# A change to a kernel

A Trainium2 kernel in raw Bass. Each change is traced through the code before it is run; then its result is given, and at the end why.

## The inputs

The reference program's inputs, by name, type and shape:

~~~text
L0_attn_hidden_states: float32 [4, 1024, 256]
L0_attn_Wq: float32 [256, 256]
L0_attn_bq: float32 [256]
L0_attn_Wk: float32 [256, 256]
L0_attn_bk: float32 [256]
L0_attn_Wv: float32 [256, 256]
L0_attn_bv: float32 [256]
L0_attn_Wo: float32 [256, 256]
L0_attn_bo: float32 [256]
L0_attn_emb_rel_k: float32 [1, 9, 16]
L0_attn_emb_rel_v: float32 [1, 9, 16]
L0_ffn_gate_w: float32 [256, 8]
L0_ffn_gate_b: float32 [8]
L0_ffn_w1: float32 [8, 256, 1024]
L0_ffn_w3: float32 [8, 256, 1024]
L0_ffn_w2: float32 [8, 1024, 256]
~~~

## The kernel

This version passes the check below. Parts that the changes do not touch are left out, as marked.

~~~python
import concourse.bass as bass
from concourse import mybir
from contextlib import ExitStack
F32 = mybir.dt.float32
BF16 = mybir.dt.bfloat16
F16 = mybir.dt.float16
ALU = mybir.AluOpType
ACT = mybir.ActivationFunctionType
AX = mybir.AxisListType
P = 128
NB, L, E = 4, 1024, 256
H, D = 16, 16
T = NB * L
NT = T // P
TB = L // P
KC = E // P
CH = 512
NC = T // CH
CT = CH // P
W = 4
NM = 2 * W + 1
HG = 4
NG = NB * H // HG
# ... lines 24 to 27 left out
X = 8
F = 1024
FC = F // P
TS = 2 * P
XE = E + 4
NS = 2 * T // TS + X - 1
N_ZERO = NS * TS // P // 6
# ... lines 35 to 40 left out
def after(eng, sem, value):
    if not (isinstance(value, int) and value <= 0):
        eng.wait_ge(sem, value)
def scratch(nc):
    def dram(name, shape, dt):
        return nc.dram_tensor(name, shape, dt, kind="Internal").ap()
    return dict(
# ... lines 48 to 51 left out
        vx=dram("vx_rows", [T, H * VW], F32),
        sq=dram("q_stack", [NB, H // HG, HG, ROWS, L], BF16),
        sk=dram("k_stack", [NB, H // HG, HG, ROWS, L], BF16),
        xs=dram("slot_rows", [NS * TS, XE], F32),
        moe=dram("expert_sums", [T + P, E], F32),
    )
def norm_and_project(nc, c, dr, x, Wq, bq, Wk, bk, Wv, bv, rel_k, gate_w, gate_b, band, dst, meta, spare, table, iota_e, slot_expert):
    with ExitStack() as ctx:
        def sb(name, shape, dt=F32):
            return ctx.enter_context(nc.sbuf_tensor("a_" + name, shape, dt))
# ... lines 62 to 70 left out
        relk = sb("relk", [P, NM])
        hmask = sb("hmask", [P, 8])
        rk = sb("rk", [P, NM, 8])
# ... lines 74 to 86 left out
        vx = sb("vx", [P, CT, H, VW])
# ... lines 88 to 104 left out
        RELW = NM * H
# ... lines 106 to 114 left out
        with nc.Block() as block:
            @block.sync
            def _(sp):
# ... lines 118 to 123 left out
                sp.dma_start(bvb[:], bv.rearrange("(o e) -> o e", o=1).broadcast_to([P, E])).then_inc(w_in, 16)
# ... lines 125 to 128 left out
                sp.dma_start(gb[:], gate_b.rearrange("(o e) -> o e", o=1).broadcast_to([P, X])).then_inc(w_in, 16)
                sp.wait_ge(const_ok, 1)
                for a in (dr["k"], dr["v"]):
                    for r in (0, W + T):
                        sp.dma_start(a[r:r + W, :], zpad[:]).then_inc(st_pad, 16)
                def put_xn(n):
                    sp.wait_ge(xn_ok, n + 1)
                    sp.dma_start(rows_view(dr["xn"])[n], xn[:]).then_inc(st_xn, 16)
                    if not isinstance(n, int) or n + 1 < NC:
                        sp.dma_start(xt[:], x_v[n + 1]).then_inc(x_in, 16)
                def put_part(n, b, u, p):
                    sp.wait_ge(part_ok[p], n + 1)
                    for a, (stack, (j0, j1, step)) in enumerate(((dr["sq"], Q_PLACES[p]), (dr["sk"], K_PLACES[p]))):
                        count = len(range(j0, j1, step))
                        for k in range(KC):
# ... lines 144 to 146 left out
                            sp.dma_start(rows[:, j0:j1:step, :], src.broadcast_to([P, count, CH])).then_inc(st_part[p], 16)
                def chunk(n, u, b):
# ... lines 149 to 151 left out
                    sp.dma_start(rows_view(dr["v"], W)[n], vrow[:]).then_inc(st_v, 16)
                    sp.dma_start(rows_view(dr["vx"])[n], vx[:].rearrange("p i h v -> p i (h v)")).then_inc(st_v, 16)
                    sp.wait_ge(krow_ok, n + 1)
                    sp.dma_start(rows_view(dr["q"])[n], qrow[:]).then_inc(st_rows, 16)
                    sp.dma_start(rows_view(dr["k"], W)[n], krow[:]).then_inc(st_rows, 16)
# ... lines 157 to 170 left out
            def _(pool):
# ... lines 172 to 184 left out
                nc.gpsimd.tensor_tensor(rk[:], relk[:].rearrange("p (m o) -> p m o", o=1).broadcast_to([P, NM, 8]),
                                        hmask[:].rearrange("p (o h) -> p o h", o=1).broadcast_to([P, NM, 8]),
                                        ALU.mult).then_inc(const_ok, 1)
            @block.vector
            def _(dve):
                def normed(n):
# ... lines 191 to 198 left out
                    nc.vector.tensor_tensor(mv[:, 0, :], st[:, :, 1], st[:, :, 4], ALU.add)
                    nc.vector.tensor_tensor(mv[:, 1, :], st[:, :, 1], st[:, :, 4], ALU.subtract)
                    link(nc.vector.tensor_tensor(mv[:, 2, :], st[:, :, 2], st[:, :, 5], ALU.add), 2)
                    nc.vector.tensor_scalar(mv[:, 0, :], mv[:, 0, :], 0.5, None, ALU.mult)
                    nc.vector.tensor_scalar(mv[:, 2, :], mv[:, 2, :], 1.0 / E, EPS, ALU.mult, ALU.add)
                    link(nc.vector.scalar_tensor_tensor(out=mv[:, 1, :], in0=mv[:, 1, :], scalar=0.25, in1=mv[:, 1, :],
                                                        op0=ALU.mult, op1=ALU.mult), 3)
                    nc.vector.tensor_tensor(std[:], mv[:, 1, :], mv[:, 2, :], ALU.add).then_inc(var_ok, 1)
                    dve.wait_ge(std_ok, n + 1)
                    link(nc.vector.reciprocal(rstd[:], std[:]), 4)
                    after(dve, tp_ok, n)
                    after(dve, st_xn, 16 * n)
# ... lines 211 to 214 left out
                def values(n):
                    dve.wait_ge(v_ok, n + 1)
                    after(dve, st_v, 32 * n)
                    for u in range(2):
                        src = pv[:, u, :].rearrange("p (i e) -> p i e", i=2)
                        b = bvb[:].rearrange("p (o e) -> p o e", o=1).broadcast_to([P, 2, E])
                        nc.vector.tensor_tensor(vrow[:, 2 * u:2 * u + 2, :], src, b, ALU.add)
                        for i in range(2):
                            last = nc.vector.tensor_tensor(
                                vx[:, 2 * u + i, :, 0:D], src[:, i, :].rearrange("p (h d) -> p h d", d=D),
                                bvb[:].rearrange("p (h d) -> p h d", d=D), ALU.add)
                    last.then_inc(v_out, 1)
                def relative(n):
                    dve.wait_ge(rel_ok, n + 1)
                    for i in range(CT):
                        o = (i % 2) * RG
                        nc.vector.tensor_tensor(logits[:, n * CT + i, :], pv[:, i // 2, o + RELW:o + RG], gb[:], ALU.add)
                        src = pv[:, i // 2, o:o + RELW].rearrange("p (c m h) -> p c m h", c=2, m=NM)
                        for k in range(KC):
                            last = nc.vector.tensor_tensor(
                                band[:, n * CT + i, :, k * 8:(k + 1) * 8], src[:, k, :, :],
                                c["edge"][:, n * CT + i, :].rearrange("p (m o) -> p m o", o=1).broadcast_to([P, NM, 8]),
                                ALU.add)
                    last.then_inc(rel_out, 1)
                def chunk(n, u, b):
# ... lines 240 to 243 left out
                    after(dve, part_ok[2], n)
# ... lines 245 to 247 left out
                    after(dve, st_part[2], 16 * 2 * KC * n)
# ... lines 249 to 254 left out
            def _(act):
# ... lines 256 to 263 left out
                def chunk(n, u, b):
                    more = not isinstance(n, int) or n + 1 < NC
                    if more:
                        root(n + 1)
                    act.wait_ge(qk_ok, n + 1)
                    after(act, rest_ok, n)
# ... lines 270 to 275 left out
                    after(act, st_part[0], 16 * 2 * KC * n)
                    nc.scalar.copy(part[0][:], qkT[:]).then_inc(part_ok[0], 1)
                    if more:
                        keep_normed(n + 1, 1 - u)
                    act.wait_ge(rows_ok, n + 1)
                    after(act, st_rows, 32 * n)
# ... lines 282 to 290 left out
                    after(act, part_ok[2], n)
                    after(act, st_part[1], 16 * 2 * KC * n)
# ... lines 293 to 300 left out
            def _(pe):
                def columns(n):
                    pe.wait_ge(xn_ok, n + 1)
                    after(pe, xnT_ok, n)
# ... lines 305 to 308 left out
                def chunk(n, u, b):
                    pe.wait_ge(xnT_ok, n + 1)
                    for a in range(2 * KC):
                        m = a % KC
                        if m == 0:
                            after(pe, (qrow_ok, krow_ok)[a // KC], n)
# ... lines 315 to 317 left out
                    last.then_inc(qk_ok, 1)
                    after(pe, rel_out, n)
                    for i in range(CT):
                        for k in range(KC):
                            last = nc.tensor.matmul(pv[:, i // 2, (i % 2) * E:(i % 2 + 1) * E], xnT[:, u, k, i * P:(i + 1) * P],
                                                    w["v"][:, k, :], start=(k == 0), stop=(k == KC - 1))
                    last.then_inc(v_ok, 1)
                    if not isinstance(n, int) or n + 1 < NC:
                        columns(n + 1)
                    pe.wait_ge(qkT_ok, n + 1)
                    for a in range(2):
                        for i in range(CT):
                            for k in range(KC):
                                o = (i % 2) * E + k * P
                                last = nc.tensor.transpose(pqk[:, 2 * a + i // 2, o:o + P],
                                                           qkT[:, a * KC + k, i * P:(i + 1) * P], c["ident"][:])
                    last.then_inc(rows_ok, 1)
                    pe.wait_ge(v_out, n + 1)
                    for i in range(CT):
                        for k in range(KC):
                            o = (i % 2) * RG + k * NM * 8
                            last = nc.tensor.matmul(pv[:, i // 2, o:o + NM * 8], qkT[:, k, i * P:(i + 1) * P],
                                                    rk[:].rearrange("p m h -> p (m h)"), start=True, stop=True)
                        o = (i % 2) * RG + RELW
                        for k in range(KC):
                            last = nc.tensor.matmul(pv[:, i // 2, o:o + X], xnT[:, u, k, i * P:(i + 1) * P], gw[:, k, :],
                                                    start=(k == 0), stop=(k == KC - 1))
                    last.then_inc(rel_ok, 1)
                columns(0)
                pe.wait_ge(w_in, 16 * N_LOAD)
                pe.wait_ge(const_ok, 7)
                chunks(pe, chunk)
            route(nc, block, ctx, logits, rel_out, pT, dst, meta, spare, table, iota_e, slot_expert)
def attention(nc, c, dr, band, bmax, neg, oa, dst, meta, spare, w1, w3, wsum):
    XS = 2 * TB * HG
    PIECES, FOLDS = 2, 4
    HF = XS // X
    MLEAD = 9
    QUOTA = 52
    X1 = TB * HG
    B1, B2, BP = 2, 3, 4
    with ExitStack() as ctx:
        def sb(name, shape, dt=F32):
            return ctx.enter_context(nc.sbuf_tensor("t_" + name, shape, dt))
        def ps(name, shape, dt=F32):
            return ctx.enter_context(nc.psum_tensor("t_" + name, shape, dt))
        def sem(name):
            return ctx.enter_context(nc.semaphore("t_" + name))
        def sems(name):
            return [sem(f"{name}{i}") for i in range(2)]
        q1 = sb("q1", [P, 2, HG, L], BF16)
        k1 = sb("k1", [P, 2, HG, L], BF16)
        q2 = sb("q2", [P, 2, HG, L], BF16)
        k2 = sb("k2", [P, 2, HG, L], BF16)
        vx = sb("vx", [P, 2, TB, HG * VW])
        pr = sb("pr", [P, BP, HG, CH])
        mx = sb("mx", [P, HG, TB])
        seen = sb("seen", [P, 2, L], BF16)
        mb = sb("mb", [P, HG, TB])
        mparts = sb("mparts", [P, 4, HG, TB], BF16)
        mt = sb("mt", [2 * HG * TB, P], BF16)
        ot = sb("ot", [P, CH])
        zero = sb("zero", [P, 1, XE])
        xn = sb("xn", [P, 2, CT, XE])
        qw = sb("qw", [P, 2, E])
        kw = sb("kw", [P, 2, NM * E])
        dot = sb("dot", [P, 2, NM * H])
        xn_in, sent, zero_ok, zero_out = sems("xn_in"), sems("sent"), sem("zero_ok"), sem("zero_out")
        sums_out, meta_ok = sem("sums_out"), sem("meta_ok")
        win_early, win_in = sems("win_early"), sems("win_in")
        mul_ok, sum_ok, band_ok, bmax_ok = sem("mul_ok"), sem("sum_ok"), sem("band_ok"), sem("bmax_ok")
        fold_ok = sem("fold_ok")
        s1 = ps("s1", [P, B1, L])
        s2 = ps("s2", [P, B2, CH])
        po = ps("po", [P, CH])
        in1, in2, vin, ones_ok = sems("in1_"), sems("in2_"), sems("vin"), sem("ones_ok")
        zeros_ok, wsum_ok, wsum_in = sem("zeros_ok"), sem("wsum_ok"), sems("wsum_in")
        s1_ok, mx_ok, chain, mparts_ok, mt_ps_ok, mt_ok, m_in = (
            sem("s1_ok"), sem("mx_ok"), sem("chain"), sem("mparts_ok"), sem("mt_ps_ok"), sem("mt_ok"), sem("m_in"))
        s2_ok, exp_ok, pv_ok, ot_ok, otT_ok, oa_ok = (
            sem("s2_ok"), sem("exp_ok"), sem("pv_ok"), sem("ot_ok"), sem("otT_ok"), sem("oa_ok"))
        sq = dr["sq"].rearrange("b g h r c -> (b g) r h c")
        sk = dr["sk"].rearrange("b g h r c -> (b g) r h c")
        vd = dr["vx"].rearrange("(b i p) (g v) -> b g p i v", p=P, i=TB, v=HG * VW)
        def turn(u, n):
            return (u * XS + n) % B2
        def freed(g, u, n):
            return g * XS + n - 2 + (1 if u == 0 and n < 2 else 0)
        def value_turn(k):
            half, i = k // TB, k % TB
            return half * TB * HG + max((12, 13, 14)[i] if i < 3 else 0, HG * (i + 1) + 2)
        def far_pieces(tile, half):
            a, b = max(tile * P - W, half * CH), min(tile * P + P + W, half * CH + CH)
            return [(a - half * CH, b - a, a - (tile * P - W))] if a < b else []
        def load_window(eng, t, u, came):
            eng.dma_start(qw[:, u, :], q_v[t]).then_inc(came[u], 16)
            eng.dma_start(kw[:, u, :], bass.AP(k_v[t].tensor, k_v[t].offset, [[E, P], [1, NM * E]])).then_inc(came[u], 16)
        q_v = dr["q"].rearrange("(n p) e -> n p e", p=P)
        k_v = dr["k"][0:T, :].rearrange("(n p) e -> n p e", p=P)
        with nc.Block() as block:
            @block.sync
            def _(sp):
                def load1(g, u):
                    for dst, src in ((q1, sq), (k1, sk)):
                        sp.dma_start(dst[0:ROWS, u], src[g]).then_inc(in1[u], 16)
                def load2(g, b, gg, u):
                    for dst, src in ((q2, sq), (k2, sk)):
                        sp.dma_start(dst[0:ROWS, u], src[g]).then_inc(in2[u], 16)
                    sp.dma_start(vx[:, u], vd[b, gg]).then_inc(vin[u], 16)
                def maximum(g, u):
                    sp.wait_ge(mt_ok, g + 1)
                    for j in range(MROWS):
                        sp.dma_start(q2[ROWS + j:ROWS + j + 1, u].rearrange("o h (i t) -> o (h i) t", t=P),
                                     mt[j * HG * TB:(j + 1) * HG * TB, :]).then_inc(m_in, 16)
                zeros = dr["xs"].rearrange("(z r p) e -> z p r e", p=P, r=6)
                load1(0, 0)
                load_window(sp, 0, 0, win_early)
# ... lines 435 to 462 stand in the diff
                step(10, 3, 0, 0)
                step(11, 3, 1, 1)
                step(12, 3, 2, 0)
                step(13, 3, 3, 1, more1=False)
                step(14, 0, 0, 0, more1=False, more2=False)
                sp.wait_ge(sums_out, 16)
            @block.gpsimd
            def _(pool):
                for u in range(2):
                    nc.gpsimd.memset(k2[ROWS:ROWS + MROWS, u], 1.0).then_inc(ones_ok, 1)
                pool.wait_ge(ones_ok, 2)
                nc.gpsimd.memset(zero[:], 0.0).then_inc(zero_ok, 1)
                pool.wait_ge(zero_ok, 1)
                nc.gpsimd.tensor_copy(zero[:, 0, E:E + 1], spare[:]).then_inc(zero_ok, 1)
                xn_v = dr["xn"].rearrange("(c i p) e -> c p i e", p=P, i=CT)
                def window_products(t, u, k, more=True):
                    if t < TB + 2:
                        pool.wait_ge(win_early[u], 32 * (k + 1))
                    else:
                        pool.wait_ge(win_in[u], 32 * (k + 1 - (TB + 2) // 2))
                    held = kw[:, u, :].rearrange("p (m e) -> p m e", m=NM)
                    nc.gpsimd.tensor_tensor(held, held, qw[:, u:u + 1, :].broadcast_to([P, NM, E]), ALU.mult).then_inc(mul_ok, 1)
                    terms = kw[:, u, :].rearrange("p (q d) -> p q d", d=D)
                    pool.wait_ge(mul_ok, t + 1)
                    for f in range(FOLDS):
                        w = D >> (f + 1)
                        if f < FOLDS - 1:
                            nc.gpsimd.tensor_tensor(terms[:, :, 0:w], terms[:, :, 0:w], terms[:, :, w:2 * w],
                                                    ALU.add).then_inc(fold_ok, 1)
                            pool.wait_ge(fold_ok, (FOLDS - 1) * t + f + 1)
                        else:
                            after(pool, band_ok, t - 1)
                            nc.gpsimd.tensor_tensor(dot[:, u, :].rearrange("p (q o) -> p q o", o=1), terms[:, :, 0:w],
                                                    terms[:, :, w:2 * w], ALU.add).then_inc(sum_ok, 1)
                    if more:
                        pool.wait_ge(sum_ok, t + 1)
                        load_window(pool, t + 2, u, win_in)
                def load_rows(m):
                    after(pool, sent[m % 2], 2 * CT * 16 * (m // 2))
                    pool.dma_start(xn[:, m % 2, :, 0:E], xn_v[m]).then_inc(xn_in[m % 2], 16)
                    nc.gpsimd.tensor_copy(xn[:, m % 2, :, E:XE], meta[:, m * CT:(m + 1) * CT, :]).then_inc(meta_ok, 1)
                def send(t):
                    m = t // CT
                    if t == 0:
                        pool.wait_ge(zero_out, 16 * N_ZERO)
                    if t % CT == 0:
                        if 1 < m + 1 < NC:
                            load_rows(m + 1)
                        pool.wait_ge(xn_in[m % 2], 16 * (m // 2 + 1))
                        pool.wait_ge(meta_ok, m + 1)
                    for k in range(2):
                        nc.gpsimd.indirect_dma_start(
                            out=dr["xs"], out_offset=bass.IndirectOffsetOnAxis(ap=dst[:, t, k:k + 1], axis=0),
                            in_=xn[:, m % 2, t % CT, :], in_offset=None).then_inc(sent[m % 2], 16)
                load_rows(0)
                load_rows(1)
                for t in range(NT):
                    window_products(t, t % 2, t // 2, more=TB <= t < NT - 2)
                    if t >= TB:
                        for r in range((t - TB) * NT // (NT - TB), (t - TB + 1) * NT // (NT - TB)):
                            send(r)
                for u in range(2):
                    pool.wait_ge(sent[u], 16 * NT)
            @block.tensor
            def _(pe):
                def pass1(g, u, n):
                    h, i, buf = n // TB, n % TB, n % B1
                    if n == 0:
                        after(pe, mt_ok, g)
                    after(pe, mx_ok, g * X1 + n - B1 + 1)
                    for half in range(2):
                        last = nc.tensor.matmul(s1[:, buf, half * CH:(half + 1) * CH], q1[0:ROWS, u, h, i * P:(i + 1) * P],
                                                k1[0:ROWS, u, h, half * CH:(half + 1) * CH], start=True, stop=True)
                    last.then_inc(s1_ok, 1)
                def pass2(g, u, n):
                    half, i, h, bank = n // (TB * HG), n // HG % TB, n % HG, turn(u, n)
                    after(pe, exp_ok, freed(g, u, n))
# ... lines 540 to 547 left out
                def values(g, u, k):
                    half, i = k // TB, k % TB
                    pe.wait_ge(exp_ok, g * XS + HG * (k + 1))
                    if i == 0:
                        after(pe, oa_ok, 2 * g + half)
                    for h in range(HG):
# ... lines 554 to 566 left out
                def group(g, u, k, more=True, carried=True):
# ... lines 568 to 570 left out
                    if more:
                        pe.wait_ge(in1[1 - u], 32 * (k + u))
                    done = 0
                    for n in range(XS):
                        pass2(g, u, n)
                        while more and done < min(X1, -(-X1 * (n + 1) // QUOTA)):
                            pass1(g + 1, 1 - u, done)
                            done += 1
                        if n == 2 and carried:
                            values(g - 1, 1 - u, 2 * TB - 1)
                        if n == 7 and carried:
                            output_rows(g - 1, 1)
                        if n == TB * HG + 7:
                            output_rows(g, 0)
                        for k in range(2 * TB - 1):
                            if n == value_turn(k):
                                values(g, u, k)
                        if n == XS - MLEAD and more:
                            maximum_rows(g + 1)
                pe.wait_ge(ones_ok, 2)
                pe.wait_ge(in1[0], 32)
                for n in range(X1):
                    pass1(0, 0, n)
                maximum_rows(0)
                group(0, 0, 1, carried=False)
                with pe.Fori(0, NG // 2 - 1) as r:
                    group(2 * r + 1, 1, r + 1)
                    group(2 * r + 2, 0, r + 2)
                group(NG - 1, 1, NG // 2, more=False)
                values(NG - 1, 1, 2 * TB - 1)
                output_rows(NG - 1, 1)
            @block.vector
            def _(dve):
                CHAIN = 3
                bmax_v = bmax[:].rearrange("p (b i) (g h) -> p b g h i", i=TB, h=HG)
                neg_v = neg[:].rearrange("p (b i) (g h) -> p b g h i", i=TB, h=HG)
                def window(t, u, piece):
                    if piece == 0:
                        dve.wait_ge(sum_ok, t + 1)
                        scores = band[:, t, :, :].rearrange("p m h -> p (m h)")
                        nc.vector.tensor_tensor(scores, scores, dot[:, u, :], ALU.add).then_inc(band_ok, 1)
                    else:
                        dve.wait_ge(band_ok, t + 1)
                        nc.vector.tensor_reduce(bmax[:, t, :], band[:, t, :, :].rearrange("p m h -> p h m"),
                                                AX.X, ALU.max).then_inc(bmax_ok, 1)
                def maxima(b, v):
                    def link(ins, k):
                        ins.then_inc(chain, 1)
                        dve.wait_ge(chain, g * CHAIN + k)
                    g, u = NG // NB * b + v, v % 2
                    g0, more = isinstance(b, int) and g == 0, not isinstance(b, int) or b < NB - 1
                    for n in range(X1):
                        h, i, buf = n // TB, n % TB, n % B1
                        if g0 and n % HG >= HG - PIECES:
                            window(n // HG, n // HG % 2, n % HG - (HG - PIECES))
                        elif more and not g0 and n in range(8, 8 + 2 * PIECES, 2):
                            window(TB * (b + 1) + 2 * v, 0, (n - 8) // 2)
                        dve.wait_ge(s1_ok, g * X1 + n + 1)
                        nc.vector.tensor_tensor_reduce(
                            out=seen[:, buf, :], in0=s1[:, buf, :], in1=c["hide"][:, (TB - 1 - i) * P:(TB - 1 - i) * P + L],
                            scale=1.0, scalar=LOW, op0=ALU.add, op1=ALU.max, accum_out=mx[:, h, i:i + 1]).then_inc(mx_ok, 1)
                    dve.wait_ge(mx_ok, (g + 1) * X1)
                    dve.wait_ge(bmax_ok, TB * (b + 1))
                    link(nc.vector.tensor_tensor(mb[:], mx[:], bmax_v[:, b, v], ALU.max), 1)
                    link(nc.vector.tensor_scalar(mparts[:, 0], mb[:], -1.0, None, ALU.mult), 2)
                    link(nc.vector.scalar_tensor_tensor(out=mparts[:, 1], in0=mb[:], scalar=-1.0, in1=mparts[:, 0],
                                                        op0=ALU.mult, op1=ALU.subtract), 3)
                    nc.vector.tensor_tensor(neg_v[:, b, v], mparts[:, 0], mparts[:, 1], ALU.add).then_inc(mparts_ok, 1)
                    if g0:
                        for piece in range(PIECES):
                            window(TB, 0, piece)
                    if more:
                        for piece in range(PIECES):
                            window(TB * (b + 1) + 2 * v + 1, 1, piece)
                nc.vector.memset(mparts[:], 0.0).then_inc(zeros_ok, 1)
                dve.wait_ge(zeros_ok, 1)
                for b in range(NB):
                    for v in range(NG // NB):
                        maxima(b, v)
                dve.wait_ge(mparts_ok, NG)
                nc.vector.tensor_tensor(band[:], band[:], neg[:].rearrange("p n (o h) -> p n o h", o=1).broadcast_to(
                    [P, NT, NM, H]), ALU.add)
            @block.scalar
            def _(act):
                def copy_sums(g, half):
                    act.wait_ge(pv_ok, 2 * TB * g + TB * (half + 1))
                    nc.scalar.copy(ot[:], po[:]).then_inc(ot_ok, 1)
                oa_v = oa[:].rearrange("p (b s i) (g h) v -> p b s g i h v", i=CT, s=2, h=HG)
                def keep_rows(b, v, half):
                    act.wait_ge(otT_ok, 2 * (NG // NB * b + v) + half + 1)
                    nc.scalar.copy(oa_v[:, b, half, v],
                                   po[:].rearrange("p (i h v) -> p i h v", h=HG, v=VW)[:, :, :, 0:D + 1]).then_inc(oa_ok, 1)
                def keep_maximum(g):
                    act.wait_ge(mt_ps_ok, g + 1)
                    after(act, m_in, 16 * MROWS * g)
                    nc.scalar.copy(mt[:], s1[0:2 * HG * TB, 0, 0:P // 2].bitcast(BF16)).then_inc(mt_ok, 1)
                wsrc = [a[e].rearrange("(k p) f -> p k f", p=P) for a in (w1, w3) for e in range(X)]
                def load_weights(i):
                    act.dma_start(kw[:, i % 2, 0:KC * F].rearrange("p (k f) -> p k f", k=KC), wsrc[i]).then_inc(wsum_in[i % 2], 16)
                def sum_weights(i):
                    act.wait_ge(wsum_in[i % 2], 16 * (i // 2 + 1))
                    w = kw[:, i % 2, 0:KC * F]
                    nc.scalar.activation(w, w, ACT.Abs, accum_out=wsum[:, i:i + 1]).then_inc(wsum_ok, 1)
                    if i + 2 < 2 * X:
                        act.wait_ge(wsum_ok, i + 1)
                        load_weights(i + 2)
                def exps(b, v, before=None):
                    g, u = NG // NB * b + v, v % 2
                    for n in range(XS):
                        k = n // HG
                        act.wait_ge(s2_ok, g * XS + n + 1)
                        if n % HG == 0:
                            after(act, pv_ok, g * 2 * TB + k - BP + 1)
                        nc.scalar.activation(pr[:, k % BP, n % HG], s2[:, turn(u, n)], ACT.Exp).then_inc(exp_ok, 1)
# ... lines 685 to 688 left out
                        if n == TB * HG + 3:
                            copy_sums(g, 0)
                        if n == TB * HG + 8:
# ... lines 692 to 694 left out
                        if isinstance(b, int) and b == NB - 1:
                            if v == 0 and n == XS // 2:
                                act.wait_ge(sum_ok, NT)
# ... lines 698 to 714 left out
def route(nc, block, ctx, logits, logits_ok, psum, dst, meta, spare, table, iota_e, slot_expert):
    I32 = mybir.dt.int32
    def sb(name, shape, dt=F32):
        return ctx.enter_context(nc.sbuf_tensor("r_" + name, shape, dt))
# ... lines 719 to 751 left out
    def over_x(a):
        return a.rearrange("p (n o) -> p n o", o=1).broadcast_to([P, NT, X])
    def over_n(a):
        return a.rearrange("p (o e) -> p o e", o=1).broadcast_to([P, NT, X])
# ... lines 756 to 773 left out
    def _(dve):
# ... lines 775 to 782 left out
        for k, src in ((0, logits), (1, rest)):
            then(nc.vector.tensor_reduce(m[:, k, :], src[:], AX.X, ALU.max))
            then(nc.vector.tensor_tensor(eq[:], src[:], over_x(m[:, k, :]), ALU.is_equal))
            then(nc.vector.scalar_tensor_tensor(out=cand[:], in0=eq[:], scalar=-float(X), in1=over_n(iota_e[:]),
                                                op0=ALU.mult, op1=ALU.add))
            then(nc.vector.tensor_reduce(first[:, k, :], cand[:], AX.X, ALU.min))
            then(nc.vector.tensor_scalar_add(first[:, k, :], first[:, k, :], float(X)))
            then(nc.vector.tensor_tensor(hot[:, k], over_n(iota_e[:]), over_x(first[:, k, :]), ALU.is_equal))
            if k == 0:
                then(nc.vector.scalar_tensor_tensor(out=rest[:], in0=hot[:, 0], scalar=FAR, in1=logits[:],
                                                    op0=ALU.mult, op1=ALU.add))
        nc.vector.tensor_tensor(chosen[:], hot[:, 0], hot[:, 1], ALU.add).then_inc(chosen_ok, 1)
# ... lines 795 to 805 left out
        while step < NT:
            then(nc.vector.tensor_copy(scan[:, 1 - a, 0:step, :], scan[:, a, 0:step, :]))
            then(nc.vector.tensor_tensor(scan[:, 1 - a, step:, :], scan[:, a, step:, :], scan[:, a, 0:NT - step, :], ALU.add))
            a, step = 1 - a, 2 * step
        then(nc.vector.tensor_tensor(over[:], scan[:, a, NT - 1, :].rearrange("p (e o) -> p e o", o=1).broadcast_to([P, X, KMAX]),
                                     iota_k[:].rearrange("p (o k) -> p o k", o=1).broadcast_to([P, X, KMAX]), ALU.is_gt))
        then(nc.vector.tensor_reduce(slots[:], over[:], AX.X, ALU.add))
        then(nc.vector.tensor_copy(ends[:, 0, :], slots[:]))
        b, step = 0, 1
        while step < X:
            then(nc.vector.tensor_copy(ends[:, 1 - b, 0:step], ends[:, b, 0:step]))
            then(nc.vector.tensor_tensor(ends[:, 1 - b, step:], ends[:, b, step:], ends[:, b, 0:X - step], ALU.add))
# ... lines 818 to 821 left out
        then(nc.vector.tensor_tensor(place[:], place[:], pc.rearrange("p (n e) -> p n e", e=X), ALU.add))
        then(nc.vector.tensor_tensor(place[:], place[:], over_n(start[:]), ALU.add))
        for k in range(2):
            then(nc.vector.tensor_tensor(pick[:, k], hot[:, k], place[:], ALU.mult))
            then(nc.vector.tensor_reduce(where[:, k, :], pick[:, k], AX.X, ALU.add))
        then(nc.vector.tensor_tensor(past[:], iota_s[:].rearrange("p (s o) -> p s o", o=1).broadcast_to([P, NS, X]),
                                     ends[:, b, :].rearrange("p (o e) -> p o e", o=1).broadcast_to([P, NS, X]), ALU.is_ge))
        then(nc.vector.tensor_reduce(slot_expert[:], past[:], AX.X, ALU.add))
# ... lines 830 to 842 left out
def finish_and_experts(nc, c, dr, x, Wo, bo, rel_v, band, oa, w1, w3, w2, table, iota_e, slot_expert, wsum):
    with ExitStack() as ctx:
        def sb(name, shape, dt=F32):
            return ctx.enter_context(nc.sbuf_tensor("e_" + name, shape, dt))
# ... lines 847 to 871 left out
        xr = sb("xr", [P, 2, ST, XE])
# ... lines 873 to 883 left out
        py = ps("py", [P, ST, CH])
# ... lines 885 to 890 left out
        xs = dr["xs"].rearrange("(s i p) e -> s p i e", p=P, i=ST)
        M0 = P // H
        R1 = (NM - M0) * H
# ... lines 894 to 898 left out
        pick = sb("pick", [P, H, M0])
        hsel = sb("hsel", [P, H])
        rvm = sb("rvm", [P, 2, H, D])
        vs = sb("vs", [P, 2, NM, E])
        xt = sb("xt", [P, 2, E])
        xb = sb("xb", [P, 2, E])
        e = sb("e", [P, 2, NM * H])
        prod = sb("prod", [P, 2, NM, E])
        eT0 = sb("eT0", [P, 2, P])
        eT1 = sb("eT1", [R1, 2, P])
        es = sb("es", [P, H])
        z = sb("z", [P, H])
        rz = sb("rz", [P, H])
# ... lines 912 to 919 left out
        band_ok, e_ok, prod_ok, et_ps_ok, et_ok, rv_ok = (
            sem("band_ok"), sem("e_ok"), sem("prod_ok"), sem("et_ps_ok"), sem("et_ok"), sem("rv_ok"))
# ... lines 922 to 925 left out
        def windows(n):
            v = dr["v"][0:T, :].rearrange("(n p) e -> n p e", p=P)[n]
            return bass.AP(v.tensor, v.offset, [[E, P], [1, NM * E]])
# ... lines 929 to 947 left out
        with nc.Block() as block:
            @block.sync
            def _(sp):
# ... lines 951 to 955 left out
                def load_split(s, m):
                    after(sp, wl_ok, 2 * NPC * s - (NPC if m == 0 else 0))
# ... lines 958 to 969 left out
                sp.dma_start(bob[:], bo.rearrange("(o e) -> o e", o=1).broadcast_to([P, E])).then_inc(c_in, 16)
                for m in range(NM):
                    r = m % M0 * H
                    sp.dma_start(rv[r:r + H, m // M0, :], rel_v[0, m:m + 1, :].broadcast_to([H, D])).then_inc(c_in, 16)
# ... lines 974 to 978 left out
            def _(pool):
                def put(s, u, k):
# ... lines 981 to 984 left out
                    for i in range(ST):
                        if i > 0:
                            pool.wait_ge(y_out[u], 32 * k + 16 * i)
                        nc.gpsimd.indirect_dma_start(
                            out=dr["moe"], out_offset=bass.IndirectOffsetOnAxis(ap=token[:, u, i:i + 1], axis=0),
                            in_=y[:, u, i, :], in_offset=None, compute_op=ALU.add).then_inc(y_out[u], 16)
# ... lines 991 to 993 left out
                def products(t, u, k):
                    pool.wait_ge(v_in[u], 32 * (k + 1))
                    after(pool, res_ok, t - 1)
                    nc.gpsimd.tensor_tensor(xb[:, u, :], xt[:, u, :], bob[:], ALU.add)
                    after(pool, on_ok, t - 1)
                    nc.gpsimd.tensor_tensor(
                        prod[:, u].rearrange("p m (h d) -> p (m h) d", d=D),
                        vs[:, u].rearrange("p m (h d) -> p (m h) d", d=D),
                        e[:, u, :].rearrange("p (q o) -> p q o", o=1).broadcast_to([P, NM * H, D]),
# ... lines 1003 to 1018 left out
                nc.gpsimd.affine_select(out=pick[:], in_=pick[:], compare_op=ALU.not_equal, fill=1.0, base=0,
                                        pattern=[[-1, H], [-H, M0]], channel_multiplier=1).then_inc(set_ok, 1)
                pool.wait_ge(c_in, 16 * (2 + NM))
# ... lines 1022 to 1027 left out
            def _(pe):
                def columns(s, u, k):
                    pe.wait_ge(x_in[u], 16 * (k + 1))
                    after(pe, xl_ok, s)
# ... lines 1032 to 1035 left out
                def hidden(s, u, f):
                    before = f - PA if f >= PA else max(g for g in range(FC) if g % PA == f % PA) - FC
                    after(pe, h_ok, s * FC + before + 1)
# ... lines 1039 to 1044 left out
                def outputs(s, u, f):
                    pe.wait_ge(h_ok, s * FC + f + 1)
                    if f == 0:
                        after(pe, y_ok, s)
# ... lines 1049 to 1053 left out
                def exp_columns(t, j):
                    pe.wait_ge(e_ok, t + 1)
                    after(pe, ont_ok, t)
                    nc.tensor.transpose(pcol[:, 0, 0:P], e[:, j, 0:P], c["ident"][:])
                    nc.tensor.transpose(pcol[0:R1, 0, P:2 * P], e[:, j, P:P + R1], c["ident"][:]).then_inc(et_ps_ok, 1)
                def relative(t, j):
# ... lines 1060 to 1062 left out
                    after(pe, on_ok, t)
                    after(pe, res_ok, t)
# ... lines 1065 to 1073 left out
                def project(t, j):
                    if isinstance(t, int) and t == 0:
                        pe.wait_ge(c_in, 16 * (2 + NM))
# ... lines 1077 to 1080 left out
                def slot(s, u, k, tiles=True):
# ... lines 1082 to 1086 left out
                    for f in range(FC):
# ... lines 1088 to 1092 left out
                        elif not first:
# ... lines 1094 to 1108 left out
            def _(act):
# ... lines 1110 to 1112 left out
                def split_high(s, u, m, piece):
                    if piece == 0:
                        act.wait_ge(ws_in[m], 16 * (s + 1))
                    w = F // 2
                    k, cols = piece // 2, slice(piece % 2 * w, (piece % 2 + 1) * w)
                    nc.scalar.activation(wh[:, u, m, k, cols], ws[:, m, k, cols], ACT.Copy,
                                         scale=up[:, m, bass.ds(s, 1)]).then_inc(wh_ok, 1)
                def keep_outputs(s, u, k):
                    act.wait_ge(y_ps, s + 1)
                    act.wait_ge(gate_ok, s + 1)
                    after(act, y_out[u], 32 * k)
# ... lines 1124 to 1126 left out
                def take_exps(t, u):
                    after(act, on_ok, t - 1)
                    nc.scalar.copy(e[:, u], band[:, t].rearrange("p m h -> p (m h)")).then_inc(e_ok, 1)
# ... lines 1130 to 1136 left out
                def slot(s, u, k, tiles=True):
                    first, final = isinstance(s, int) and s == 0, isinstance(s, int) and s == NS - 1
                    if first:
                        nc.scalar.activation(band[:].rearrange("p n m h -> p (n m h)"),
                                             band[:].rearrange("p n m h -> p (n m h)"), ACT.Exp).then_inc(band_ok, 1)
                        act.wait_ge(band_ok, 1)
# ... lines 1143 to 1146 left out
                    for f in range(FC):
                        act.wait_ge(a_ok, s * FC + f + 1)
                        after(act, h_ok, s * FC + f - 1)
# ... lines 1150 to 1165 left out
            def _(dve):
# ... lines 1167 to 1171 left out
                def totals(t, j):
                    dve.wait_ge(e_ok, t + 1)
                    link(nc.vector.tensor_reduce(es[:], e[:, j, :].rearrange("p (m h) -> p h m", h=H), AX.X, ALU.add))
                    linked(t, 1)
                    link(nc.vector.tensor_tensor(z[:], es[:], oa[:, t, :, D], ALU.add))
                    linked(t, 2)
                    link(nc.vector.reciprocal(rz[:], z[:]))
                def window_sum(t, j, part):
                    dve.wait_ge(prod_ok, t + 1)
                    cols = slice(part * P, (part + 1) * P)
                    link(nc.vector.tensor_reduce(o1[:, cols], prod[:, j, :, cols].rearrange("p m e -> p e m"), AX.X, ALU.add))
                def rows(t, j):
                    linked(t, 5)
                    link(nc.vector.tensor_tensor(o2[:].rearrange("p (h d) -> p h d", d=D), o1[:].rearrange("p (h d) -> p h d", d=D),
                                                 oa[:, t, :, 0:D], ALU.add))
                    dve.wait_ge(rv_ok, t + 1)
                    after(dve, att_ok, t)
                    linked(t, 6)
                    link(nc.vector.tensor_tensor(o3[:], o2[:], prow[:, 0, :], ALU.add))
                    linked(t, 7)
                    after(dve, on_ps_ok, t - 1)
                    nc.vector.tensor_tensor(on[:, j, :].rearrange("p (h d) -> p h d", d=D),
                                            o3[:].rearrange("p (h d) -> p h d", d=D),
                                            rz[:].rearrange("p (h o) -> p h o", o=1).broadcast_to([P, H, D]),
                                            ALU.mult).then_inc(on_ok, 1)
                def result(t, j):
                    dve.wait_ge(att_ok, t + 1)
                    nc.vector.tensor_tensor(res[:, t, :], prow[:, 1, :], xb[:, j, :], ALU.add).then_inc(res_ok, 1)
# ... lines 1200 to 1203 left out
                def split_low(s, u, m, piece):
                    dve.wait_ge(wh_ok, 2 * NPC * s + NPC * m + piece + 1)
                    w = F // 2
                    k, cols = piece // 2, slice(piece % 2 * w, (piece % 2 + 1) * w)
                    nc.vector.scalar_tensor_tensor(out=wl[:, u, m, k, cols], in0=ws[:, m, k, cols], scalar=up[:, m, bass.ds(s, 1)],
                                                   in1=wh[:, u, m, k, cols], op0=ALU.mult, op1=ALU.subtract).then_inc(wl_ok, 1)
                def rows_of(s, u, k):
                    dve.wait_ge(x_in[u], 16 * (k + 1))
                    after(dve, y_out[u], 32 * k)
# ... lines 1213 to 1218 left out
                    nc.vector.tensor_tensor(gate[:, u], share[:, u], xr[:, u, :, E + 1], ALU.add).then_inc(gate_ok, 1)
# ... lines 1220 to 1241 left out
                then(nc.vector.tensor_reduce(wmax[:], px[0:2 * X, 0, 0:P], AX.X, ALU.max))
# ... lines 1243 to 1245 left out
                then(nc.vector.tensor_tensor(slot_is[:], iota_e[:].rearrange("p (o e) -> p o e", o=1).broadcast_to([P, NS, X]),
                                             slot_expert[:].rearrange("p (s o) -> p s o", o=1).broadcast_to([P, NS, X]),
                                             ALU.is_equal))
                for m in range(2):
                    then(nc.vector.tensor_tensor(picked[:], slot_is[:],
                                                 bound[:, m:m + 1, :].broadcast_to([P, NS, X]), ALU.mult))
                    then(nc.vector.tensor_reduce(slot_bound[:, m, :], picked[:], AX.X, ALU.add))
# ... lines 1253 to 1260 left out
                nc.vector.tensor_reduce(hsel[:], pick[:], AX.X, ALU.add).then_inc(chain, 1)
                dve.wait_ge(chain, 1)
                dve.wait_ge(c_in, 16 * (2 + NM))
                for k, rows_in in ((0, P), (1, R1)):
                    last = nc.vector.tensor_tensor(
                        rvm[0:rows_in, k], rv[0:rows_in, k, :].rearrange("p (o d) -> p o d", o=1).broadcast_to([rows_in, H, D]),
                        hsel[0:rows_in, :].rearrange("p (h o) -> p h o", o=1).broadcast_to([rows_in, H, D]), ALU.mult)
                last.then_inc(chain, 1)
                slots(dve, slot)
def combine(nc, dr, res, out):
    with ExitStack() as ctx:
        def sb(name, shape, dt=F32):
            return ctx.enter_context(nc.sbuf_tensor("c_" + name, shape, dt))
# ... lines 1274 to 1278 left out
        y_v = dr["moe"][0:T, :].rearrange("(n i p) e -> n p i e", p=P, i=CT)
        out_v = out.rearrange("(n i p) e -> n p i e", p=P, i=CT)
        with nc.Block() as block:
# ... lines 1282 to 1286 left out
            def _(dve):
                for n in range(NC):
                    dve.wait_ge(y_in[n], 16)
                    nc.vector.tensor_tensor(o[:, n], y[:, n], res[:, n * CT:(n + 1) * CT, :], ALU.add).then_inc(o_ok, 1)
# ... lines 1291 to 1296 left out
def constants(nc, c):
    with ExitStack() as ctx:
        made = ctx.enter_context(nc.semaphore("const_made"))
        with nc.Block() as block:
            @block.gpsimd
            def _(pool):
# ... lines 1303 to 1322 left out
                then(nc.gpsimd.affine_select(out=first, in_=first, compare_op=ALU.is_ge, fill=FAR, base=-W,
                                             pattern=[[0, NB], [1, NM]], channel_multiplier=1))
                then(nc.gpsimd.affine_select(out=final, in_=final, compare_op=ALU.is_ge, fill=FAR, base=P - 1 + W,
                                             pattern=[[0, NB], [-1, NM]], channel_multiplier=-1))
def build(nc, x, Wq, bq, Wk, bk, Wv, bv, Wo, bo, rel_k, rel_v, gate_w, gate_b, w1, w3, w2, out, stages=9):
    with ExitStack() as ctx:
        def sb(name, shape, dt=F32):
            return ctx.enter_context(nc.sbuf_tensor(name, shape, dt))
        c = dict(ident=sb("ident", [P, P]), ident16=sb("ident16", [P, P], BF16), far=sb("far", [P, BW], BF16),
                 hide=sb("hide", [P, HIDE], BF16),
                 edge=sb("edge", [P, NT, NM]))
# ... lines 1334 to 1336 left out
        dr = scratch(nc)
        band = sb("band", [P, NT, NM, H])
        neg = sb("neg", [P, NT, H])
        oa = sb("oa", [P, NT, H, D + 1])
# ... lines 1341 to 1348 left out
        with ExitStack() as early:
            def sb_early(name, shape, dt=F32):
                return early.enter_context(nc.sbuf_tensor(name, shape, dt))
            bmax = sb_early("bmax", [P, NT, H])
            norm_and_project(nc, c, dr, x, Wq, bq, Wk, bk, Wv, bv, rel_k, gate_w, gate_b, band, dst, meta, spare, table, iota_e, slot_expert)
            if stages < 2: return
            if stages == 2: return
            attention(nc, c, dr, band, bmax, neg, oa, dst, meta, spare, w1, w3, wsum)
            if stages < 4: return
        finish_and_experts(nc, c, dr, x, Wo, bo, rel_v, band, oa, w1, w3, w2, table, iota_e, slot_expert, wsum)
        combine(nc, dr, oa[:].rearrange("p n h v -> p n (h v)")[:, :, 0:E], out)
# ... lines 1360 to 1376 left out
~~~

## The check

Each version is built for the chip and then run in the instruction-level simulator with its race detector on. The run must end, and the outputs must be finite and agree with the reference within bounds. A version can fail by a data race, a semaphore race, a deadlock, NaN or inf, wrong values, a read of memory that it has not written, or a refusal by the build. The simulator fills memory that was never written with NaN and refuses most reads of bytes that still belong to an earlier tile.

## Change 1, to the kernel above

~~~diff
--- before.py
+++ after.py
@@ -435,28 +435,30 @@
                 load_window(sp, 1, 1, win_early)
                 load2(0, 0, 0, 0)
                 load1(1, 1)
-                sp.wait_ge(zero_ok, 2)
                 for t in range(2, TB + 2):
                     sp.wait_ge(sum_ok, t - 1)
                     load_window(sp, t, t % 2, win_early)
-                    for z in range((t - 2) * N_ZERO // TB, (t - 1) * N_ZERO // TB):
-                        sp.dma_start(zeros[z], zero[:].broadcast_to([P, 6, XE])).then_inc(zero_out, 16)
-                sums = dr["moe"].rearrange("(n p) e -> p n e", p=P)
-                sp.dma_start(sums, zero[:, :, 0:E].broadcast_to([P, NT + 1, E])).then_inc(sums_out, 16)
                 maximum(0, 0)
                 load2(1, 0, 1, 1)
                 def step(g, b2, g2, u, more1=True, more2=True):
+                    maximum(g + 1, 1 - u)
                     if more1:
                         sp.wait_ge(s1_ok, X1 * (g + 2))
                         load1(g + 3, 1 - u)
-                    maximum(g + 1, 1 - u)
                     if more2:
                         sp.wait_ge(pv_ok, 2 * TB * (g + 1))
                         load2(g + 2, b2, g2, u)
                 sp.wait_ge(s1_ok, X1)
                 load1(2, 0)
+                sp.wait_ge(zero_ok, 2)
+                for z in range(N_ZERO // 2):
+                    sp.dma_start(zeros[z], zero[:].broadcast_to([P, 6, XE])).then_inc(zero_out, 16)
                 step(0, 0, 2, 0)
+                for z in range(N_ZERO // 2, N_ZERO):
+                    sp.dma_start(zeros[z], zero[:].broadcast_to([P, 6, XE])).then_inc(zero_out, 16)
                 step(1, 0, 3, 1)
+                sums = dr["moe"].rearrange("(n p) e -> p n e", p=P)
+                sp.dma_start(sums, zero[:, :, 0:E].broadcast_to([P, NT + 1, E])).then_inc(sums_out, 16)
                 with sp.Fori(0, NB - 2) as r:
                     for v in range(4):
                         step(4 * r + 2 + v, r + 1, v, v % 2)
~~~

### Trace

1. The hunk, in order.
   - `sp.wait_ge(zero_ok, 2)` moves from before the window loop to after `load1(2, 0)`.
   - The zero stores to `dr["xs"]` (`zero_out`) leave the window loop. They become two batches, one before and one after `step(0, 0, 2, 0)`.
   - The `sums` store to `dr["moe"]` (`sums_out`) moves behind `step(1, 0, 3, 1)`.
   - In `step`, `maximum(g + 1, 1 - u)` moves ahead of `load1(g + 3, 1 - u)`. It touches `mt_ok`, `m_in`, `q2`, `s1_ok`, `in1` and `q1/k1`.

2. Counts. NS = 2·4096/256 + 7 = 39, and N_ZERO = 39·256/128/6 = 78/6 = 13. The first batch is z = 0..5, six stores, so `zero_out` reaches 96. The second is z = 6..12, seven stores, reaching 208. Every z is still stored once, and 208 = 16·13 is what `send` waits for. The totals agree; only their place on SP's stream differs.

3. Does `maximum` ahead of `load1` starve the tensor engine? In step(g), `maximum(g+1)` waits for mt_ok ≥ g+2.
   - That needs pass1 of group g+1, which runs inside group(g) from `in1` data. Group 1 was loaded by `load1(1, 1)`, group 2 by `load1(2, 0)`, and group g+1 generally by step g−2.
   - The delayed load is for g+3, first read in group(g+2). The s1_ok wait at X1·(g+2) still stands before the overwrite of slot 1−u.
   - The rows of `q2` slot 1−u were reloaded in step g−1 after its pv_ok wait. The swap alone holds neither a loop nor a race on the printed lines.

4. Who waits for the stores that moved? `send(0)` on the pool has `pool.wait_ge(zero_out, 16 * N_ZERO)`, i.e. 208. The pool loop runs `window_products(t, ...)` and then, if t ≥ TB = 8, `send(r)` for r in range((t−8)·32//24, (t−7)·32//24). At t = 8 the range is 0..0, so `send(0)` is met straight after window 8. Window 9's products come after it in the pool's program.
   - Trips t = 0..7 need only `win_early`, loaded by SP's loop with sum_ok ≥ t−1. Trip 8 needs win_early[0] ≥ 160, five pairs (0, 2, 4, 6, 8), all issued in that loop. So sum_ok reaches 9 and the pool stands at 208.

5. What does SP need before it issues z = 6..12? All of step(0): first `maximum(1, 1)`, which waits for mt_ok ≥ 2, then s1_ok ≥ 64 and pv_ok ≥ 16. So the question is whether mt_ok can reach 2 with sum_ok fixed at 9.

6. Vector engine, maxima(0, 0): g = 0, g0 true, more true (b = 0 < 3). For n = 0..31, `window(n // HG, ...)` at n % 4 = 2, 3 uses windows 0..7, so sum_ok ≤ 8 suffices. Then `mparts_ok` rises to 1. `window(TB, 0, piece)` waits for sum_ok ≥ 9, which is met. Next, under `if more`, comes `window(TB * (b + 1) + 2 * v + 1, 1, piece)`, window 9, whose piece 0 runs `dve.wait_ge(sum_ok, 10)`. The tenth increment comes only from pool trip t = 9, behind `send(0)`. The vector engine halts before maxima(1).

7. Tensor engine: in group 0 it interleaves pass1(1, 1, n) with `after(pe, mx_ok, g * X1 + n - B1 + 1)`. n = 0 needs 31 and n = 1 needs 32, both given by maxima(0). n = 2 needs 33, the first increment of maxima(1). PE stops there, so s1_ok stays at 34, short of 64. `maximum_rows(1)`, called at n = 64 − 9 = 55, is never reached. Its body is left out, but its call place is printed.
   - mt_ok's second increment is `keep_maximum(1)`, behind `act.wait_ge(mt_ps_ok, g + 1)`. No printed line raises mt_ps_ok; by its name the maximum rows do. Even apart from mt_ok, s1_ok ≥ 64 blocks step(0).

8. The cycle: SP (step 0) waits on PE, PE on mx_ok from the vector engine, that on sum_ok 10 from the pool, and the pool on zero_out 208, whose last seven stores stand behind step(0). Could another line raise zero_out? Only the two batches raise it among printed lines of this block, and the first gives 96.

9. Remaining places. `zero_ok` ≥ 2 comes early from the pool, before any window, so its later wait is harmless. `sums` keeps its final `sums_out` wait at SP's end.

10. Weighing: the loop of steps 4–8 rests on program order and counts, so it closes on every schedule. No race or stale read was found before it. The forecast is a hang during group 0, with the pool held at `send(0)`.

Verdict before the run: it deadlocks (chance of passing: 3 in 100).

### Result

The version deadlocked.

~~~text
DeadlockException: Deadlock detected!
simulate(): machine quiescent with 64 timeline(s) still parked — deadlock:
  core 0 I-2471: parked on SemWait { wait: SyncWait { sync_type: semaphore, id: 171, ant_name: Some("t_mt_ok"), wait_mode: sem_ge_imm, wait_value: Some(2), wait_reg: None }, receive_overhead_ns: 0 }
  core 0 I-2922: parked on SemWait { wait: SyncWait { sync_type: semaphore, id: 143, ant_name: Some("t_zero_out"), wait_mode: sem_ge_imm, wait_value: Some(208), wait_reg: None }, receive_overhead_ns: 8 }
  core 0 I-3586: parked on SemWait { wait: SyncWait { sync_type: semaphore, id: 167, ant_name: Some("t_mx_ok"), wait_mode: sem_ge_imm, wait_value: Some(33), wait_reg: None }, receive_overhead_ns: 29 }
[cut]
~~~

## Trying a fix

Step 8 found this cycle. The message shows its ends: `t_mt_ok` 2 is SP's `maximum(1, 1)` (step 5), `t_zero_out` 208 the pool's `send(0)` (step 4), `t_mx_ok` 33 the tensor engine's `pass1(1, 1, 2)` (step 7). The cut list omits `sum_ok` 10 (step 6).

~~~diff
--- before.py
+++ after.py
@@ -454,7 +454,7 @@
                 for z in range(N_ZERO // 2):
                     sp.dma_start(zeros[z], zero[:].broadcast_to([P, 6, XE])).then_inc(zero_out, 16)
-                step(0, 0, 2, 0)
                 for z in range(N_ZERO // 2, N_ZERO):
                     sp.dma_start(zeros[z], zero[:].broadcast_to([P, 6, XE])).then_inc(zero_out, 16)
+                step(0, 0, 2, 0)
                 step(1, 0, 3, 1)
                 sums = dr["moe"].rearrange("(n p) e -> p n e", p=P)
~~~

All 13 stores now precede `step(0, 0, 2, 0)`. Their earlier waits need only `mt_ok` 1, `s1_ok` 32 and `zero_ok` 2, which windows 0 to 7 and group 0 supply without `send(0)`. The total stays 208, so window 9 can run. The later `sums` store is awaited in this block only at SP's end, and `maximum` ahead of `load1` keeps its waits. A hidden dependence in left-out lines is the small remaining risk. Chance of passing: 94 in 100.

The patched version passed the check.

The pass confirms that issuing all thirteen zero stores before `step(0, 0, 2, 0)` cures the deadlock; the patched version was not run on a chip. It gives up only the split: the second batch no longer stands behind that step. The moved `maximum` and `sums` were not tested alone. The forecast's "need only" leaves out the window loop's `sp.wait_ge(sum_ok, t - 1)`, up to 8, which windows 0 to 7 also meet.

## Why change 1 failed

The rule comes from the code: a queue stops at an unmet wait, so an increment placed behind a wait that depends on it never comes. In the first kernel all thirteen stores were issued in the window loop, before `maximum(0, 0)`.

A chip would hang too: the waits cannot be satisfied, which the Trainium skill's page on debugging hangs lists as a usual kernel-level cause.

The trace in hindsight. Steps 4 to 8 decided it, and the pass of the patched version bears their cycle out; the counts hold on recounting. The vector engine's wait is not in the shown part of the message, so that link is read from the code.

Step 3 has one false detail: "were reloaded in step g−1" fails at g = 0, where `load2(1, 0, 1, 1)` fills slot 1 before any step; the conclusion is unaffected. Step 4 has another: of the five pairs, `load_window(sp, 0, 0, win_early)` stands before SP's loop, as does window 1's load, so not all were "issued in that loop"; the 160 is reached all the same. Its "need only `win_early`" also leaves out `after(pool, band_ok, t - 1)`, which holds the pool from trip 2 on; the vector engine's windows in maxima(0, 0) meet it, so the pool still reaches `send(0)`.

Step 7 rested on a left-out body: that the maximum rows raise `mt_ps_ok` was taken from the name. It did not carry the verdict, since `s1_ok` at 34 also blocks the 64 that step(0) needs.

The trace named no second fault, and the patched version showed none.

To carry over. When stores move later on an issuing queue, find each wait on their semaphore and follow what stands behind it: check whether a wait now ahead of the stores depends on any of that.
